# A change to a kernel

A Trainium2 kernel in Tile for eight cores. Each change is traced through the code before it is run; then its result is given, and at the end why.

## The inputs

From the reference program:

~~~python
kernel_name = 'mk_cond_resid_d4_seqx_r8_10d49c'
~~~

The reference program's inputs, by name, type and shape, before any split over the cores:

~~~text
x: bfloat16 [128, 32, 128]
cond_8: bfloat16 [128, 8]
L0_cond_skill_gate: bfloat16 [8, 128, 512]
L0_cond_skill_up: bfloat16 [8, 128, 512]
L0_cond_skill_down: bfloat16 [8, 512, 128]
L0_cond_shared_gate: bfloat16 [128, 512]
L0_cond_shared_up: bfloat16 [128, 512]
L0_cond_shared_down: bfloat16 [512, 128]
L1_cond_W_base: bfloat16 [128, 128]
L1_cond_b_base: bfloat16 [128]
L1_cond_As: bfloat16 [8, 16, 128]
L1_cond_Bs: bfloat16 [8, 128, 16]
L2_cond_weight: bfloat16 [8, 128, 128]
L2_cond_mask: bfloat16 [128, 128]
L2_cond_bias: bfloat16 [128]
L3_cond_W_up: bfloat16 [8, 256, 128]
L3_cond_b_up: bfloat16 [8, 256]
L3_cond_W_gate: bfloat16 [8, 256, 128]
L3_cond_b_gate: bfloat16 [8, 256]
L3_cond_W_down: bfloat16 [8, 128, 256]
L3_cond_b_down: bfloat16 [8, 128]
~~~

## The kernel

This version passes the check below.

~~~python
import concourse.bass as bass
from concourse import mybir
BF = mybir.dt.bfloat16
F32 = mybir.dt.float32
AF = mybir.ActivationFunctionType
OP = mybir.AluOpType
AX = mybir.AxisListType
E, G, B = 8, 4, 16
def input_shard_spec():
    a = ("core_a", "core_b", "hbm")
    return {"x": (a, None, None), "cond_8": (a, None)}
def kernel(tc, ins, outs):
    nc = tc.nc
    with tc.sbuf_pool(name="sb", bufs=1) as sb, tc.sbuf_pool(name="wk", bufs=3) as wk, \
            tc.psum_pool(name="pa", bufs=2) as pa, tc.psum_pool(name="pb", bufs=1) as pb:
        body(tc, nc, ins, outs, sb, wk, pa, pb)
def body(tc, nc, ins, outs, sb, wk, pa, pb):
    def T(name, shape, dt=BF):
        return sb.tile(shape, dt, name=name)
    cond = T("cond", [128, B, E])
    nc.sync.dma_start(out=cond[:], in_=ins["cond_8"][:, :].flatten().partition_broadcast(128).rearrange("p (b e) -> p b e", b=B))
    x = T("x", [128, G, 128])
    nc.scalar.dma_start(out=x[:], in_=ins["x"][:, :, :].rearrange("(g b) n d -> (b n) g d", g=G))
    sg, su = T("sg", [128, 512]), T("su", [128, 512])
    sd = T("sd", [128, 4, 128])
    nc.sync.dma_start(out=sg[:], in_=ins["L0_cond_shared_gate"][:, :])
    nc.scalar.dma_start(out=su[:], in_=ins["L0_cond_shared_up"][:, :])
    nc.sync.dma_start(out=sd[:], in_=ins["L0_cond_shared_down"][:, :].rearrange("(p c) d -> p c d", c=4))
    w2, mk = T("w2", [128, 8, 128]), T("mk", [128, 8, 128])
    nc.scalar.dma_start(out=w2[:], in_=ins["L2_cond_weight"][:, :, :].rearrange("g (l o) t -> (g l) o t", l=16))
    for g in range(E):
        (nc.sync if g % 2 else nc.scalar).dma_start(out=mk[16 * g:16 * g + 16], in_=ins["L2_cond_mask"][:, :].rearrange("(l o) t -> l o t", l=16))
    wb, as_, bs = T("wb", [128, 128]), T("as", [128, 128]), T("bs", [128, E, 16])
    nc.scalar.dma_start(out=wb[:], in_=ins["L1_cond_W_base"][:, :])
    nc.scalar.dma_start(out=as_[:], in_=ins["L1_cond_As"][:, :, :].rearrange("e r c -> (e r) c"))
    nc.sync.dma_start(out=bs[:], in_=ins["L1_cond_Bs"][:, :, :].rearrange("e o r -> o e r"))
    bb, b2 = T("bb", [128, 1]), T("b2", [128, 1])
    nc.sync.dma_start(out=bb[:], in_=ins["L1_cond_b_base"][:].unsqueeze(1))
    nc.sync.dma_start(out=b2[:], in_=ins["L2_cond_bias"][:].unsqueeze(1))
    bia = T("bia", [128, 640])
    nc.gpsimd.memset(bia[:], 0.0)
    nc.sync.dma_start(out=bia[0:128:16, 0:256], in_=ins["L3_cond_b_up"][:, :])
    nc.scalar.dma_start(out=bia[0:128:16, 256:512], in_=ins["L3_cond_b_gate"][:, :])
    nc.sync.dma_start(out=bia[0:128:16, 512:640], in_=ins["L3_cond_b_down"][:, :])
    w3u, w3g, w3d = T("w3u", [128, 16, 128]), T("w3g", [128, 16, 128]), T("w3d", [128, 8, 256])
    nc.scalar.dma_start(out=w3u[:], in_=ins["L3_cond_W_up"][:, :, :].rearrange("e (l h) d -> (e l) h d", l=16))
    nc.sync.dma_start(out=w3g[:], in_=ins["L3_cond_W_gate"][:, :, :].rearrange("e (l h) d -> (e l) h d", l=16))
    nc.scalar.dma_start(out=w3d[:], in_=ins["L3_cond_W_down"][:, :, :].rearrange("e (l k) h -> (e l) k h", l=16))
    eg = [T(f"eg{e}", [128, 512]) for e in range(E)]
    eu = [T(f"eu{e}", [128, 512]) for e in range(E)]
    ed = [T(f"ed{e}", [128, 4, 128]) for e in range(E)]
    for e in range(E):
        nc.sync.dma_start(out=eg[e][:], in_=ins["L0_cond_skill_gate"][e])
        nc.scalar.dma_start(out=eu[e][:], in_=ins["L0_cond_skill_up"][e])
        nc.sync.dma_start(out=ed[e][:], in_=ins["L0_cond_skill_down"][e].rearrange("(p c) d -> p c d", c=4))
    ident = T("ident", [128, 128])
    nc.gpsimd.memset(ident[:], 0.0)
    nc.gpsimd.affine_select(out=ident[:], in_=ident[:], compare_op=OP.not_equal, fill=1.0, base=0, pattern=[[-1, 128]], channel_multiplier=1)
    m8, dl = T("m8", [128, E], F32), T("dl", [128, 16], F32)
    nc.vector.tensor_reduce(out=m8[:], in_=ident[:].rearrange("p (e l) -> p e l", e=E), axis=AX.X, op=OP.add)
    nc.vector.tensor_reduce(out=dl[:], in_=ident[:].rearrange("p (e l) -> p l e", e=E), axis=AX.X, op=OP.add)
    rev = T("rev", [128, E], F32)
    nc.gpsimd.iota(rev[:], pattern=[[-1, E]], base=E, channel_multiplier=0, allow_small_or_imprecise_dtypes=True)
    def bc_e(t):
        return t.unsqueeze(2).broadcast_to([128, B, E])
    def bc_b(t):
        return t.unsqueeze(1).broadcast_to([128, B, E])
    tt = nc.vector.tensor_tensor
    def first_max(src, n):
        m, r = T(f"m{n}", [128, B], F32), T(f"r{n}", [128, B], F32)
        c, oh = T(f"c{n}", [128, B, E], F32), T(f"oh{n}", [128, B, E], F32)
        nc.vector.tensor_reduce(out=m[:], in_=src, axis=AX.X, op=OP.max)
        tt(out=c[:], in0=src, in1=bc_e(m[:]), op=OP.is_equal)
        tt(out=c[:], in0=c[:], in1=bc_b(rev[:]), op=OP.mult)
        nc.vector.tensor_reduce(out=r[:], in_=c[:], axis=AX.X, op=OP.max)
        tt(out=oh[:], in0=c[:], in1=bc_e(r[:]), op=OP.is_equal)
        return m, oh
    m1, oh1 = first_max(cond[:], 1)
    l2 = T("l2", [128, B, E], F32)
    nc.vector.scalar_tensor_tensor(out=l2[:], in0=oh1[:], scalar=-3.0e38, in1=cond[:], op0=OP.mult, op1=OP.add)
    m2, oh2 = first_max(l2[:], 2)
    df, th = T("df", [128, B], F32), T("th", [128, B], F32)
    tt(out=df[:], in0=m1[:], in1=m2[:], op=OP.subtract)
    nc.scalar.activation(out=th[:], in_=df[:], func=AF.Tanh, scale=0.5)
    wk1, wk2 = T("wk1", [128, B], F32), T("wk2", [128, B], F32)
    nc.vector.tensor_scalar(out=wk1[:], in0=th[:], scalar1=0.5, scalar2=0.5, op0=OP.mult, op1=OP.add)
    nc.vector.tensor_scalar(out=wk2[:], in0=th[:], scalar1=-0.5, scalar2=0.5, op0=OP.mult, op1=OP.add)
    def to_partition(src, name):
        t, o = T(name + "t", [128, B, E], F32), T(name, [128, B], F32)
        tt(out=t[:], in0=src, in1=bc_b(m8[:]), op=OP.mult)
        nc.vector.tensor_reduce(out=o[:], in_=t[:], axis=AX.X, op=OP.add)
        return o
    yc = to_partition(cond[:], "yc")
    oc = to_partition(oh1[:], "oc")
    def blockdiag(col, name):
        o = T(name, [128, 16, B])
        tt(out=o[:], in0=col[:].unsqueeze(1).broadcast_to([128, 16, B]), in1=dl[:].unsqueeze(2).broadcast_to([128, 16, B]), op=OP.mult)
        return o
    yb = blockdiag(yc, "yb")
    ob = blockdiag(oc, "ob")
    ohtok = T("ohtok", [128, B, 32])
    nc.gpsimd.tensor_copy(out=ohtok[:], in_=oc[:].unsqueeze(2).broadcast_to([128, B, 32]))
    yc2 = T("yc2", [128, B], F32)
    nc.vector.tensor_scalar(out=yc2[:], in0=yc[:], scalar1=2.0, scalar2=None, op0=OP.mult)
    xt = T("xt", [128, 512])
    pxt = pb.tile([128, 512], BF, name="pxt", tag="m")
    for g in range(G):
        nc.tensor.transpose(out=pxt[:, 128 * g:128 * g + 128], in_=x[:, g, :], identity=ident[:])
    nc.scalar.copy(out=xt[:], in_=pxt[:])
    dw = T("dw", [128, B, E], F32)
    tt(out=dw[:], in0=oh1[:], in1=bc_e(wk1[:]), op=OP.mult)
    dw2 = T("dw2", [128, B, E], F32)
    tt(out=dw2[:], in0=oh2[:], in1=bc_e(wk2[:]), op=OP.mult)
    tt(out=dw[:], in0=dw[:], in1=dw2[:], op=OP.add)
    yt = pb.tile([128, 512], F32, name="yt", tag="yt")
    nc.tensor.matmul(out=yt[:], lhsT=ident[:], rhs=xt[:], start=True, stop=False)
    def expert(gw, uw, dwn, xu, last):
        for c in range(4):
            pg = pa.tile([128, 512], F32, name="pg", tag="pg")
            pu = pa.tile([128, 512], F32, name="pu", tag="pu")
            nc.tensor.matmul(out=pg[:], lhsT=gw[:, c::4], rhs=xt[:], start=True, stop=True)
            nc.tensor.matmul(out=pu[:], lhsT=uw[:, c::4], rhs=xu, start=True, stop=True)
            ge = wk.tile([128, 512], BF, name="ge")
            nc.scalar.activation(out=ge[:], in_=pg[:], func=AF.Gelu_apprx_tanh)
            h = wk.tile([128, 512], BF, name="h")
            tt(out=h[:], in0=ge[:], in1=pu[:], op=OP.mult)
            nc.tensor.matmul(out=yt[:], lhsT=dwn[:, c, :], rhs=h[:], start=False, stop=last and c == 3)
    expert(sg, su, sd, xt[:], False)
    nc.gpsimd.tensor_tensor(out=w2[:], in0=w2[:], in1=mk[:], op=OP.mult)
    nc.gpsimd.tensor_tensor(out=wb[:], in0=wb[:], in1=ident[:], op=OP.add)
    m2t = T("m2t", [128, B, 16, 8])
    for q in range(4):
        p = pa.tile([128, 2, 16, B], F32, name="psel", tag="sel")
        for k in range(2):
            o = 2 * q + k
            nc.tensor.matmul(out=p[:, k], lhsT=w2[:, o, :], rhs=yb[:], start=True, stop=False)
            nc.tensor.matmul(out=p[:, k], lhsT=ident[:], rhs=ident[:, o::8].unsqueeze(2).broadcast_to([128, 16, B]), start=False, stop=True)
        nc.vector.tensor_copy(out=m2t[:, :, :, 2 * q:2 * q + 2].rearrange("p b l o -> p o l b"), in_=p[:])
    m2f = m2t[:].rearrange("p b l o -> p (b l o)")
    pt = T("pt", [128, B, 128])
    mt = T("mt", [128, B, 128])
    for q in range(4):
        p = pa.tile([128, 4, 128], F32, name="pp", tag="sel")
        nc.tensor.matmul(out=p[:], lhsT=bs[:].rearrange("p e r -> p (e r)"), rhs=m2f[:, 512 * q:512 * q + 512], start=True, stop=True)
        tt(out=pt[:, 4 * q:4 * q + 4], in0=p[:], in1=yc2[:, 4 * q:4 * q + 4].unsqueeze(2).broadcast_to([128, 4, 128]), op=OP.mult)
        p2 = pa.tile([128, 4, 128], F32, name="pm", tag="sel")
        nc.tensor.matmul(out=p2[:], lhsT=wb[:], rhs=m2f[:, 512 * q:512 * q + 512], start=True, stop=False)
        nc.tensor.matmul(out=p2[:], lhsT=as_[:], rhs=pt[:, 4 * q:4 * q + 4], start=False, stop=True)
        nc.scalar.copy(out=mt[:, 4 * q:4 * q + 4], in_=p2[:])
    pbias = pb.tile([128, B], F32, name="pbias", tag="m")
    for b in range(B):
        nc.tensor.matmul(out=pbias[:, b:b + 1], lhsT=m2t[:, b].rearrange("p l o -> p (l o)"), rhs=bb[:], start=True, stop=True)
    b3 = T("b3", [128, B], F32)
    tt(out=b3[:], in0=pbias[:], in1=b2[:].broadcast_to([128, B]), op=OP.add)
    wut = T("wut", [128, B, 16, 16])
    wgt = T("wgt", [128, B, 16, 16])
    wdt = T("wdt", [128, 2, B, 16, 8])
    for q in range(8):
        for w3, wt, eng in ((w3u, wut, 0), (w3g, wgt, 1)):
            p = pa.tile([128, 2, 16, B], F32, name="psel", tag="sel")
            for k in range(2):
                nc.tensor.matmul(out=p[:, k], lhsT=w3[:, 2 * q + k, :], rhs=ob[:], start=True, stop=True)
            dst = wt[:, :, :, 2 * q:2 * q + 2].rearrange("p b l o -> p o l b")
            if eng:
                nc.vector.tensor_copy(out=dst, in_=p[:])
            else:
                nc.scalar.copy(out=dst, in_=p[:])
    for q in range(8):
        c, k0 = q // 4, 2 * (q % 4)
        p = pa.tile([128, 2, 16, B], F32, name="psel", tag="sel")
        for k in range(2):
            nc.tensor.matmul(out=p[:, k], lhsT=w3d[:, k0 + k, 128 * c:128 * c + 128], rhs=ob[:], start=True, stop=True)
        dst = wdt[:, c, :, :, k0:k0 + 2].rearrange("p b l o -> p o l b")
        if q % 2:
            nc.vector.tensor_scalar(out=dst, in0=p[:], scalar1=0.5, scalar2=None, op0=OP.mult)
        else:
            nc.scalar.mul(out=dst, in_=p[:], mul=0.5)
    for e in range(E):
        xu = wk.tile([128, B, 32], BF, name="xu")
        nc.gpsimd.tensor_tensor(out=xu[:], in0=xt[:].rearrange("p (b n) -> p b n", b=B), in1=dw[:, :, e:e + 1].broadcast_to([128, B, 32]), op=OP.mult)
        expert(eg[e], eu[e], ed[e], xu[:].rearrange("p b n -> p (b n)"), e == E - 1)
    x1 = T("x1", [128, 512])
    every = [T(f"every{g}", [128, 8, 128]) for g in range(G)]
    for g in range(G):
        s = slice(128 * g, 128 * g + 128)
        nc.scalar.copy(out=x1[:, s], in_=yt[:, s])
        px3 = pa.tile([128, 4, 32], F32, name="px3", tag="sel")
        for j in range(4):
            nc.tensor.matmul(out=px3[:, j], lhsT=mt[:, 4 * g + j], rhs=x1[:, 128 * g + 32 * j:128 * g + 32 * j + 32], start=True, stop=True)
        x3 = wk.tile([128, 128], BF, name="x3")
        tt(out=x3[:].rearrange("p (b n) -> p b n", b=4), in0=px3[:], in1=b3[:, 4 * g:4 * g + 4].unsqueeze(2).broadcast_to([128, 4, 32]), op=OP.add)
        pug = pa.tile([128, 4, 128], F32, name="pug", tag="pg")
        for c in range(4):
            nc.tensor.matmul(out=pug[:, c], lhsT=bia[:, 128 * c:128 * c + 128], rhs=ohtok[:, 4 * g:4 * g + 4].rearrange("p b n -> p (b n)"), start=c == 0, stop=False, skip_group_check=True)
        for c in range(4):
            wt = wut if c < 2 else wgt
            for j in range(4):
                b = 4 * g + j
                nc.tensor.matmul(out=pug[:, c, 32 * j:32 * j + 32], lhsT=wt[:, b].rearrange("p l o -> p (l o)")[:, 128 * (c % 2):128 * (c % 2) + 128],
                                 rhs=x3[:, 32 * j:32 * j + 32], start=False, stop=c == 3 and j == 3, skip_group_check=True)
        t3 = wk.tile([128, 2, 128], BF, name="t3")
        nc.scalar.activation(out=t3[:], in_=pug[:, 0:2], func=AF.Tanh, scale=0.5)
        s3 = wk.tile([128, 2, 128], BF, name="s3")
        nc.vector.scalar_tensor_tensor(out=s3[:], in0=t3[:], scalar=1.0, in1=pug[:, 0:2], op0=OP.add, op1=OP.mult)
        h3 = wk.tile([128, 2, 128], BF, name="h3")
        tt(out=h3[:], in0=s3[:], in1=pug[:, 2:4], op=OP.mult)
        po = pa.tile([128, 128], F32, name="po", tag="pu")
        nc.tensor.matmul(out=po[:], lhsT=ohtok[:, 4 * g:4 * g + 4].rearrange("p b n -> p (b n)"), rhs=bia[:, 512:640], start=True, stop=False, skip_group_check=True)
        nc.tensor.matmul(out=po[:], lhsT=x3[:], rhs=ident[:], start=False, stop=False, skip_group_check=True)
        for c in range(2):
            for j in range(4):
                nc.tensor.matmul(out=po[32 * j:32 * j + 32], lhsT=h3[:, c, 32 * j:32 * j + 32], rhs=wdt[:, c, 4 * g + j].rearrange("p l o -> p (l o)"),
                                 start=False, stop=c == 1, skip_group_check=True)
        mine = wk.tile([128, 128], BF, name="mine")
        nc.scalar.copy(out=mine[:], in_=po[:])
        with tc.collective(replica_groups=[list(range(8))], shared_outs=[every[g][:]], sems=1) as cc:
            (recv,) = cc.sems
            cc.remote_dma_broadcast_einops(every[g][:], mine[:], remote_sem=recv, repeat="R p f -> S p R f")
            cc.wait_inc(recv, 16, acquire=[every[g][:]])
        nc.sync.dma_start(out=outs[0][:, :, :].rearrange("(r g b) n d -> g (b n) r d", r=8, g=G)[g], in_=every[g][:])
~~~

## The check

Each version is built for the chip and then run in the instruction-level simulator with its race detector on. The run must end, and the outputs must be finite and agree with the reference within bounds. A version can fail by a data race, a semaphore race, a deadlock, NaN or inf, wrong values, a read of memory that it has not written, or a refusal by the build. The simulator fills memory that was never written with NaN and refuses most reads of bytes that still belong to an earlier tile. Tile gives a tile its slot at its first write; tiles of one tag take their slots in the order in which the code first writes them, while other ready work may be reordered; a deadlock over slots is found when the kernel is built.

## Change 1, to the kernel above

~~~diff
--- before.py
+++ after.py
@@ -1,220 +1,314 @@
 import concourse.bass as bass
 from concourse import mybir
+from concourse.dve_ops import TENSOR_MUL_SAT
 BF = mybir.dt.bfloat16
 F32 = mybir.dt.float32
 AF = mybir.ActivationFunctionType
 OP = mybir.AluOpType
 AX = mybir.AxisListType
+ET = mybir.EngineType
 E, G, B = 8, 4, 16
+A8 = ("core_a", "core_b", "hbm")
 def input_shard_spec():
-    a = ("core_a", "core_b", "hbm")
-    return {"x": (a, None, None), "cond_8": (a, None)}
+    return {"x": (A8, None, None), "cond_8": (A8, None), "L3_cond_W_up": (A8, None, None),
+            "L3_cond_W_gate": (A8, None, None), "L3_cond_W_down": (A8, None, None)}
 def kernel(tc, ins, outs):
     nc = tc.nc
     with tc.sbuf_pool(name="sb", bufs=1) as sb, tc.sbuf_pool(name="wk", bufs=3) as wk, \
-            tc.psum_pool(name="pa", bufs=2) as pa, tc.psum_pool(name="pb", bufs=1) as pb:
-        body(tc, nc, ins, outs, sb, wk, pa, pb)
-def body(tc, nc, ins, outs, sb, wk, pa, pb):
+            tc.psum_pool(name="ps", bufs=1) as ps:
+        with tc.manual_schedule(engines={ET.PE, ET.Activation, ET.DVE, ET.Pool, ET.SP}):
+            body(tc, nc, ins, outs, sb, wk, ps)
+def body(tc, nc, ins, outs, sb, wk, ps):
+    pe, act, dve, pool, sp = nc.tensor, nc.scalar, nc.vector, nc.gpsimd, nc.sync
     def T(name, shape, dt=BF):
         return sb.tile(shape, dt, name=name)
-    cond = T("cond", [128, B, E])
-    nc.sync.dma_start(out=cond[:], in_=ins["cond_8"][:, :].flatten().partition_broadcast(128).rearrange("p (b e) -> p b e", b=B))
-    x = T("x", [128, G, 128])
-    nc.scalar.dma_start(out=x[:], in_=ins["x"][:, :, :].rearrange("(g b) n d -> (b n) g d", g=G))
-    sg, su = T("sg", [128, 512]), T("su", [128, 512])
-    sd = T("sd", [128, 4, 128])
-    nc.sync.dma_start(out=sg[:], in_=ins["L0_cond_shared_gate"][:, :])
-    nc.scalar.dma_start(out=su[:], in_=ins["L0_cond_shared_up"][:, :])
-    nc.sync.dma_start(out=sd[:], in_=ins["L0_cond_shared_down"][:, :].rearrange("(p c) d -> p c d", c=4))
+    def P(name, shape, tag, bufs, dt=F32):
+        return ps.tile(shape, dt, name=name, tag=tag, bufs=bufs)
+    def sel(name, shape, dt=F32):
+        return P(name, shape, "sel", 3, dt)
+    def mm(out, lhsT, rhs, start=True, stop=True, **k):
+        pe.matmul(out=out, lhsT=lhsT, rhs=rhs, start=start, stop=stop, **k)
+    cond = T("cond", [B, E])
+    sp.dma_start(out=cond[:], in_=ins["cond_8"][:, :])
+    x = T("x", [128, 4, 128])
+    sp.dma_start(out=x[:], in_=ins["x"][:, :, :].rearrange("b (q j) d -> (b q) j d", j=4))
+    act.preload_act_table(AF.Gelu_apprx_tanh)
+    wb, as_, bs = T("wb", [128, 128]), T("as", [128, 128]), T("bs", [128, E, 16])
+    act.dma_start(out=wb[:], in_=ins["L1_cond_W_base"][:, :])
+    act.dma_start(out=as_[:], in_=ins["L1_cond_As"][:, :, :].rearrange("e r c -> (e r) c"))
+    act.dma_start(out=bs[:], in_=ins["L1_cond_Bs"][:, :, :].rearrange("e o r -> o e r"))
+    sg, su, sd = T("sg", [128, 512]), T("su", [128, 512]), T("sd", [128, 4, 128])
+    sp.dma_start(out=sg[:], in_=ins["L0_cond_shared_gate"][:, :])
+    sp.dma_start(out=su[:], in_=ins["L0_cond_shared_up"][:, :])
+    sp.dma_start(out=sd[:], in_=ins["L0_cond_shared_down"][:, :].rearrange("(p c) d -> p c d", c=4))
     w2, mk = T("w2", [128, 8, 128]), T("mk", [128, 8, 128])
-    nc.scalar.dma_start(out=w2[:], in_=ins["L2_cond_weight"][:, :, :].rearrange("g (l o) t -> (g l) o t", l=16))
-    for g in range(E):
-        (nc.sync if g % 2 else nc.scalar).dma_start(out=mk[16 * g:16 * g + 16], in_=ins["L2_cond_mask"][:, :].rearrange("(l o) t -> l o t", l=16))
-    wb, as_, bs = T("wb", [128, 128]), T("as", [128, 128]), T("bs", [128, E, 16])
-    nc.scalar.dma_start(out=wb[:], in_=ins["L1_cond_W_base"][:, :])
-    nc.scalar.dma_start(out=as_[:], in_=ins["L1_cond_As"][:, :, :].rearrange("e r c -> (e r) c"))
-    nc.sync.dma_start(out=bs[:], in_=ins["L1_cond_Bs"][:, :, :].rearrange("e o r -> o e r"))
+    sp.dma_start(out=w2[:], in_=ins["L2_cond_weight"][:, :, :].rearrange("g (l o) t -> (g l) o t", l=16))
+    sp.dma_start(out=mk[:], in_=ins["L2_cond_mask"][:, :].rearrange("(l o) t -> l (o t)", l=16).unsqueeze(0).broadcast_to([8, 16, 1024]))
     bb, b2 = T("bb", [128, 1]), T("b2", [128, 1])
-    nc.sync.dma_start(out=bb[:], in_=ins["L1_cond_b_base"][:].unsqueeze(1))
-    nc.sync.dma_start(out=b2[:], in_=ins["L2_cond_bias"][:].unsqueeze(1))
-    bia = T("bia", [128, 640])
-    nc.gpsimd.memset(bia[:], 0.0)
-    nc.sync.dma_start(out=bia[0:128:16, 0:256], in_=ins["L3_cond_b_up"][:, :])
-    nc.scalar.dma_start(out=bia[0:128:16, 256:512], in_=ins["L3_cond_b_gate"][:, :])
-    nc.sync.dma_start(out=bia[0:128:16, 512:640], in_=ins["L3_cond_b_down"][:, :])
-    w3u, w3g, w3d = T("w3u", [128, 16, 128]), T("w3g", [128, 16, 128]), T("w3d", [128, 8, 256])
-    nc.scalar.dma_start(out=w3u[:], in_=ins["L3_cond_W_up"][:, :, :].rearrange("e (l h) d -> (e l) h d", l=16))
-    nc.sync.dma_start(out=w3g[:], in_=ins["L3_cond_W_gate"][:, :, :].rearrange("e (l h) d -> (e l) h d", l=16))
-    nc.scalar.dma_start(out=w3d[:], in_=ins["L3_cond_W_down"][:, :, :].rearrange("e (l k) h -> (e l) k h", l=16))
+    bia = T("bia", [E, 640])
+    w3u, w3g, w3d = T("w3u", [128, 2, 128]), T("w3g", [128, 2, 128]), T("w3d", [128, 256])
+    sp.dma_start(out=w3u[:], in_=ins["L3_cond_W_up"][0].rearrange("(c h) d -> h c d", c=2))
+    sp.dma_start(out=w3g[:], in_=ins["L3_cond_W_gate"][0].rearrange("(c h) d -> h c d", c=2))
+    sp.dma_start(out=w3d[:], in_=ins["L3_cond_W_down"][0])
     eg = [T(f"eg{e}", [128, 512]) for e in range(E)]
     eu = [T(f"eu{e}", [128, 512]) for e in range(E)]
     ed = [T(f"ed{e}", [128, 4, 128]) for e in range(E)]
     for e in range(E):
-        nc.sync.dma_start(out=eg[e][:], in_=ins["L0_cond_skill_gate"][e])
-        nc.scalar.dma_start(out=eu[e][:], in_=ins["L0_cond_skill_up"][e])
-        nc.sync.dma_start(out=ed[e][:], in_=ins["L0_cond_skill_down"][e].rearrange("(p c) d -> p c d", c=4))
-    ident = T("ident", [128, 128])
-    nc.gpsimd.memset(ident[:], 0.0)
-    nc.gpsimd.affine_select(out=ident[:], in_=ident[:], compare_op=OP.not_equal, fill=1.0, base=0, pattern=[[-1, 128]], channel_multiplier=1)
-    m8, dl = T("m8", [128, E], F32), T("dl", [128, 16], F32)
-    nc.vector.tensor_reduce(out=m8[:], in_=ident[:].rearrange("p (e l) -> p e l", e=E), axis=AX.X, op=OP.add)
-    nc.vector.tensor_reduce(out=dl[:], in_=ident[:].rearrange("p (e l) -> p l e", e=E), axis=AX.X, op=OP.add)
-    rev = T("rev", [128, E], F32)
-    nc.gpsimd.iota(rev[:], pattern=[[-1, E]], base=E, channel_multiplier=0, allow_small_or_imprecise_dtypes=True)
-    def bc_e(t):
-        return t.unsqueeze(2).broadcast_to([128, B, E])
-    def bc_b(t):
-        return t.unsqueeze(1).broadcast_to([128, B, E])
-    tt = nc.vector.tensor_tensor
-    def first_max(src, n):
-        m, r = T(f"m{n}", [128, B], F32), T(f"r{n}", [128, B], F32)
-        c, oh = T(f"c{n}", [128, B, E], F32), T(f"oh{n}", [128, B, E], F32)
-        nc.vector.tensor_reduce(out=m[:], in_=src, axis=AX.X, op=OP.max)
-        tt(out=c[:], in0=src, in1=bc_e(m[:]), op=OP.is_equal)
-        tt(out=c[:], in0=c[:], in1=bc_b(rev[:]), op=OP.mult)
-        nc.vector.tensor_reduce(out=r[:], in_=c[:], axis=AX.X, op=OP.max)
-        tt(out=oh[:], in0=c[:], in1=bc_e(r[:]), op=OP.is_equal)
-        return m, oh
-    m1, oh1 = first_max(cond[:], 1)
-    l2 = T("l2", [128, B, E], F32)
-    nc.vector.scalar_tensor_tensor(out=l2[:], in0=oh1[:], scalar=-3.0e38, in1=cond[:], op0=OP.mult, op1=OP.add)
-    m2, oh2 = first_max(l2[:], 2)
-    df, th = T("df", [128, B], F32), T("th", [128, B], F32)
-    tt(out=df[:], in0=m1[:], in1=m2[:], op=OP.subtract)
-    nc.scalar.activation(out=th[:], in_=df[:], func=AF.Tanh, scale=0.5)
-    wk1, wk2 = T("wk1", [128, B], F32), T("wk2", [128, B], F32)
-    nc.vector.tensor_scalar(out=wk1[:], in0=th[:], scalar1=0.5, scalar2=0.5, op0=OP.mult, op1=OP.add)
-    nc.vector.tensor_scalar(out=wk2[:], in0=th[:], scalar1=-0.5, scalar2=0.5, op0=OP.mult, op1=OP.add)
-    def to_partition(src, name):
-        t, o = T(name + "t", [128, B, E], F32), T(name, [128, B], F32)
-        tt(out=t[:], in0=src, in1=bc_b(m8[:]), op=OP.mult)
-        nc.vector.tensor_reduce(out=o[:], in_=t[:], axis=AX.X, op=OP.add)
-        return o
-    yc = to_partition(cond[:], "yc")
-    oc = to_partition(oh1[:], "oc")
-    def blockdiag(col, name):
-        o = T(name, [128, 16, B])
-        tt(out=o[:], in0=col[:].unsqueeze(1).broadcast_to([128, 16, B]), in1=dl[:].unsqueeze(2).broadcast_to([128, 16, B]), op=OP.mult)
-        return o
-    yb = blockdiag(yc, "yb")
-    ob = blockdiag(oc, "ob")
-    ohtok = T("ohtok", [128, B, 32])
-    nc.gpsimd.tensor_copy(out=ohtok[:], in_=oc[:].unsqueeze(2).broadcast_to([128, B, 32]))
+        sp.dma_start(out=eg[e][:], in_=ins["L0_cond_skill_gate"][e])
+        sp.dma_start(out=eu[e][:], in_=ins["L0_cond_skill_up"][e])
+        sp.dma_start(out=ed[e][:], in_=ins["L0_cond_skill_down"][e].rearrange("(p c) d -> p c d", c=4))
+    every3 = T("every3", [128, 8, 768])
+    every = [T(f"every{g}", [64, 8, 256]) for g in range(G)]
+    cctx = tc.collective(replica_groups=[list(range(8))], shared_outs=[every3[:]] + [t[:] for t in every], sems=5)
+    cc = cctx.__enter__()
+    ident, identf = T("ident", [128, 128]), T("identf", [B, B], F32)
+    pool.memset(ident[:], 0.0)
+    pool.affine_select(out=ident[:], in_=ident[:], compare_op=OP.not_equal, fill=1.0, base=0, pattern=[[-1, 128]], channel_multiplier=1)
+    tri = T("tri", [B, B])
+    pool.memset(tri[:], 32.0)
+    pool.affine_select(out=tri[:], in_=tri[:], compare_op=OP.is_ge, fill=0.0, base=0, pattern=[[1, B]], channel_multiplier=-1)
+    iot = T("iot", [B, E], F32)
+    pool.iota(iot[:], pattern=[[1, E]], base=0, channel_multiplier=0, allow_small_or_imprecise_dtypes=True)
+    base = T("base", [1, E])
+    pool.iota(base[:], pattern=[[512, E]], base=-32, channel_multiplier=0, allow_small_or_imprecise_dtypes=True)
+    one, c32 = T("one", [1, B]), T("c32", [B, 1])
+    pool.memset(one[:], 1.0)
+    pool.memset(c32[:], 32.0)
+    id768 = T("id768", [B, B], F32)
+    pool.tensor_scalar(out=id768[:], in0=ident[0:B, 0:B], scalar1=768.0, scalar2=None, op0=OP.mult)
+    pool.tensor_copy(out=identf[:], in_=ident[0:B, 0:B])
+    xs = T("xs", [128, E, 512])
+    pool.memset(xs[:, :, 0:32], 0.0)
+    pool.dma_start(out=bb[:], in_=ins["L1_cond_b_base"][:].unsqueeze(1))
+    pool.dma_start(out=b2[:], in_=ins["L2_cond_bias"][:].unsqueeze(1))
+    pool.dma_start(out=bia[:, 0:256], in_=ins["L3_cond_b_up"][:, :])
+    pool.dma_start(out=bia[:, 256:512], in_=ins["L3_cond_b_gate"][:, :])
+    pool.dma_start(out=bia[:, 512:640], in_=ins["L3_cond_b_down"][:, :])
+    dl = T("dl", [128, 16], F32)
+    dve.tensor_reduce(out=dl[:], in_=ident[:].rearrange("p (e l) -> p l e", e=E), axis=AX.X, op=OP.add)
+    mx, mi = T("mx", [B, E]), T("mi", [B, E], mybir.dt.uint32)
+    dve.max(out=mx[:], in_=cond[:])
+    dve.max_index(out=mi[:], in_max=mx[:], in_values=cond[:])
+    df, th, w12 = T("df", [B, 1], F32), T("th", [B, 1], F32), T("w12", [B, 2], F32)
+    dve.tensor_tensor(out=df[:], in0=mx[:, 0:1], in1=mx[:, 1:2], op=OP.subtract)
+    mif = T("mif", [B, 2], F32)
+    dve.tensor_copy(out=mif[:], in_=mi[:, 0:2])
+    act.activation(out=th[:], in_=df[:], func=AF.Tanh, scale=0.5)
+    oh = T("oh", [B, 2, E])
+    dve.tensor_tensor(out=oh[:], in0=iot[:].unsqueeze(1).broadcast_to([B, 2, E]), in1=mif[:].unsqueeze(2).broadcast_to([B, 2, E]), op=OP.is_equal)
+    i16 = ident[0:B, 0:B]
+    pyc = sel("pyc", [128, B])
+    crep = T("crep", [B, E, 16])
+    pool.tensor_copy(out=crep[:], in_=cond[:].unsqueeze(2).broadcast_to([B, E, 16]))
+    mm(pyc[:], crep[:].rearrange("b e l -> b (e l)"), i16)
+    pcum = sel("pcum", [B, E])
+    mm(pcum[:], one[:], base[:], stop=False)
+    mm(pcum[:], tri[:], oh[:, 0], start=False, stop=False)
+    mm(pcum[:], tri[:], oh[:, 1], start=False)
+    posf, junk = T("posf", [B, 2], F32), T("junk", [B, 2, E], F32)
+    for k in range(2):
+        dve.scalar_tensor_tensor(out=junk[:, k], in0=pcum[:], scalar=1.0, in1=oh[:, k], op0=OP.mult, op1=OP.mult, accum_out=posf[:, k:k + 1])
+    prow = sel("prow", [1, 56])
+    mm(prow[:, 40:56], mif[:, 0:1], id768[:])
+    mm(prow[:, 32:40], c32[:], oh[:, 0], stop=False)
+    mm(prow[:, 32:40], c32[:], oh[:, 1], start=False)
+    for k in range(2):
+        mm(prow[:, B * k:B * k + B], posf[:, k:k + 1], identf[:])
+    idx = T("idx", [1, 56], mybir.dt.int32)
+    dve.tensor_copy(out=idx[:, 0:32], in_=prow[:, 0:32])
+    dve.tensor_scalar(out=idx[:, 32:40], in0=prow[:, 32:40], scalar1=32.0, scalar2=None, op0=OP.max)
+    dve.tensor_copy(out=idx[:, 40:56], in_=prow[:, 40:56])
+    def regs(engine, lo, hi, top):
+        return nc.values_load_multi_w_load_instructions(idx[0:1, lo:hi], engines=[engine], min_val=0, max_val=top,
+                                                        skip_runtime_bounds_check_because="slots and counts are computed above and bounded by 8 regions of 512 columns")[1]
+    xt = T("xt", [128, 512])
+    pxt = P("pxt", [128, 4, 128], "px3", 1, BF)
+    for j in range(4):
+        pe.transpose(out=pxt[:, j], in_=x[:, j, :], identity=ident[:])
+    act.copy(out=xt[:].rearrange("p (q j) -> p j q", j=4), in_=pxt[:])
+    posv = regs(ET.DVE, 0, 32, 4064)
+    xsf = xs[:].rearrange("p e n -> p (e n)")
+    for k in range(2):
+        for b in range(B):
+            dve.tensor_copy(out=xsf[:, bass.ds(posv[B * k + b], 32)], in_=xt[:, 32 * b:32 * b + 32])
+    shp, moved = {}, {}
+    for nm, et, eng in (("pe", ET.PE, pe), ("act", ET.Activation, act), ("dve", ET.DVE, dve)):
+        n = regs(et, 32, 40, 512)
+        shp[nm] = [eng.shape_register(e) for e in range(E)]
+        moved[nm] = [eng.move_shape(shp[nm][4 * h:4 * h + 4], [[(1, v)] for v in n[4 * h:4 * h + 4]]) for h in range(2)]
+    pos0 = regs(ET.PE, 0, 16, 4064)
+    dve.tensor_scalar(out=w12[:, 0:1], in0=th[:], scalar1=0.5, scalar2=0.5, op0=OP.mult, op1=OP.add)
+    dve.tensor_scalar(out=w12[:, 1:2], in0=th[:], scalar1=-0.5, scalar2=0.5, op0=OP.mult, op1=OP.add)
+    yb = T("yb", [128, 16, B])
+    dve.tensor_tensor(out=yb[:], in0=pyc[:].unsqueeze(1).broadcast_to([128, 16, B]), in1=dl[:].unsqueeze(2).broadcast_to([128, 16, B]), op=OP.mult)
     yc2 = T("yc2", [128, B], F32)
-    nc.vector.tensor_scalar(out=yc2[:], in0=yc[:], scalar1=2.0, scalar2=None, op0=OP.mult)
-    xt = T("xt", [128, 512])
-    pxt = pb.tile([128, 512], BF, name="pxt", tag="m")
-    for g in range(G):
-        nc.tensor.transpose(out=pxt[:, 128 * g:128 * g + 128], in_=x[:, g, :], identity=ident[:])
-    nc.scalar.copy(out=xt[:], in_=pxt[:])
-    dw = T("dw", [128, B, E], F32)
-    tt(out=dw[:], in0=oh1[:], in1=bc_e(wk1[:]), op=OP.mult)
-    dw2 = T("dw2", [128, B, E], F32)
-    tt(out=dw2[:], in0=oh2[:], in1=bc_e(wk2[:]), op=OP.mult)
-    tt(out=dw[:], in0=dw[:], in1=dw2[:], op=OP.add)
-    yt = pb.tile([128, 512], F32, name="yt", tag="yt")
-    nc.tensor.matmul(out=yt[:], lhsT=ident[:], rhs=xt[:], start=True, stop=False)
-    def expert(gw, uw, dwn, xu, last):
-        for c in range(4):
-            pg = pa.tile([128, 512], F32, name="pg", tag="pg")
-            pu = pa.tile([128, 512], F32, name="pu", tag="pu")
-            nc.tensor.matmul(out=pg[:], lhsT=gw[:, c::4], rhs=xt[:], start=True, stop=True)
-            nc.tensor.matmul(out=pu[:], lhsT=uw[:, c::4], rhs=xu, start=True, stop=True)
-            ge = wk.tile([128, 512], BF, name="ge")
-            nc.scalar.activation(out=ge[:], in_=pg[:], func=AF.Gelu_apprx_tanh)
-            h = wk.tile([128, 512], BF, name="h")
-            tt(out=h[:], in0=ge[:], in1=pu[:], op=OP.mult)
-            nc.tensor.matmul(out=yt[:], lhsT=dwn[:, c, :], rhs=h[:], start=False, stop=last and c == 3)
-    expert(sg, su, sd, xt[:], False)
-    nc.gpsimd.tensor_tensor(out=w2[:], in0=w2[:], in1=mk[:], op=OP.mult)
-    nc.gpsimd.tensor_tensor(out=wb[:], in0=wb[:], in1=ident[:], op=OP.add)
-    m2t = T("m2t", [128, B, 16, 8])
-    for q in range(4):
-        p = pa.tile([128, 2, 16, B], F32, name="psel", tag="sel")
+    act.mul(out=yc2[:], in_=pyc[:], mul=2.0)
+    pool.tensor_tensor(out=w2[:], in0=w2[:], in1=mk[:], op=OP.mult)
+    pool.tensor_tensor(out=wb[:], in0=wb[:], in1=ident[:], op=OP.add)
+    yt = P("yt", [128, 512], "px3", 1)
+    mm(yt[:], ident[:], xt[:], stop=False)
+    hsh = []
+    for c in range(4):
+        pg, pu = P("pg", [128, 512], "pg", 2), P("pu", [128, 512], "pu", 2)
+        mm(pg[:], sg[:, c::4], xt[:])
+        mm(pu[:], su[:, c::4], xt[:])
+        ge = wk.tile([128, 512], BF, name="ge")
+        act.activation(out=ge[:], in_=pg[:], func=AF.Gelu_apprx_tanh)
+        h = wk.tile([128, 512], BF, name="h")
+        dve.tensor_tensor(out=h[:], in0=ge[:], in1=pu[:], op=OP.mult)
+        hsh.append(h)
+        if c:
+            mm(yt[:], sd[:, c - 1, :], hsh[c - 1][:], start=False, stop=False)
+    pw = sel("pw", [128, 2, B])
+    for k in range(2):
+        mm(pw[:, k], w12[:, k:k + 1].broadcast_to([B, 128]), identf[:])
+    wk12 = T("wk12", [128, 2, B], F32)
+    act.copy(out=wk12[:], in_=pw[:])
+    poh = sel("poh", [E, B])
+    mm(poh[:], oh[:, 0], i16)
+    ohtok = T("ohtok", [E, B, 32])
+    act.copy(out=ohtok[:], in_=poh[:].unsqueeze(2).broadcast_to([E, B, 32]))
+    mm(yt[:], sd[:, 3, :], hsh[3][:], start=False, stop=True)
+    xb = T("xb", [128, 512])
+    act.copy(out=xb[:], in_=yt[:])
+    mine3 = T("mine3", [128, 768])
+    p3 = sel("p3", [128, 6, 128], BF)
+    for c in range(2):
+        pe.transpose(out=p3[:, c], in_=w3u[:, c], identity=ident[:])
+        pe.transpose(out=p3[:, 2 + c], in_=w3g[:, c], identity=ident[:])
+        pe.transpose(out=p3[:, 4 + c], in_=w3d[:, 128 * c:128 * c + 128], identity=ident[:])
+    act.copy(out=mine3[:, 0:512], in_=p3[:, 0:4])
+    act.mul(out=mine3[:, 512:768], in_=p3[:, 4:6], mul=0.5)
+    cc.remote_dma_broadcast_einops(every3[:], mine3[:], remote_sem=cc.sems[4], repeat="R p f -> S p R f")
+    m2t, pt = T("m2t", [128, B, 16, 8]), T("pt", [128, B, 128])
+    mt, mtw = T("mt", [128, B, 128]), T("mtw", [128, 2, B, 128])
+    m2f = m2t[:].rearrange("p b l o -> p (b l o)")
+    def m2_piece(q):
+        p = sel("psel", [128, 2, 16, B])
         for k in range(2):
             o = 2 * q + k
-            nc.tensor.matmul(out=p[:, k], lhsT=w2[:, o, :], rhs=yb[:], start=True, stop=False)
-            nc.tensor.matmul(out=p[:, k], lhsT=ident[:], rhs=ident[:, o::8].unsqueeze(2).broadcast_to([128, 16, B]), start=False, stop=True)
-        nc.vector.tensor_copy(out=m2t[:, :, :, 2 * q:2 * q + 2].rearrange("p b l o -> p o l b"), in_=p[:])
-    m2f = m2t[:].rearrange("p b l o -> p (b l o)")
-    pt = T("pt", [128, B, 128])
-    mt = T("mt", [128, B, 128])
+            mm(p[:, k], w2[:, o, :], yb[:], stop=False)
+            mm(p[:, k], ident[:], ident[:, o::8].unsqueeze(2).broadcast_to([128, 16, B]), start=False)
+        act.copy(out=m2t[:, :, :, 2 * q:2 * q + 2].rearrange("p b l o -> p o l b"), in_=p[:])
+    def pt_piece(q):
+        p = sel("pp", [128, 4, 128])
+        mm(p[:], bs[:].rearrange("p e r -> p (e r)"), m2f[:, 512 * q:512 * q + 512])
+        dve.tensor_tensor(out=pt[:, 4 * q:4 * q + 4], in0=p[:], in1=yc2[:, 4 * q:4 * q + 4].unsqueeze(2).broadcast_to([128, 4, 128]), op=OP.mult)
+    def mt_piece(q):
+        p = sel("pm", [128, 4, 128])
+        mm(p[:], wb[:], m2f[:, 512 * q:512 * q + 512], stop=False)
+        mm(p[:], as_[:], pt[:, 4 * q:4 * q + 4], start=False)
+        act.copy(out=mt[:, 4 * q:4 * q + 4], in_=p[:])
+        for k in range(2):
+            pool.tensor_tensor(out=mtw[:, k, 4 * q:4 * q + 4], in0=mt[:, 4 * q:4 * q + 4], in1=wk12[:, k, 4 * q:4 * q + 4].unsqueeze(2).broadcast_to([128, 4, 128]), op=OP.mult)
+    px = {}
+    def px_piece(q):
+        if q == 0:
+            px[0] = P("px3", [128, B, 32], "px3", 1)
+            mm(px[0][:], ident[:], b2[:].broadcast_to([128, 512]), stop=False, skip_group_check=True)
+        for b in range(4 * q, 4 * q + 4):
+            mm(px[0][:, b], m2t[:, b].rearrange("p l o -> p (l o)"), bb[:].broadcast_to([128, 32]), start=False, stop=False, skip_group_check=True)
+            mm(px[0][:, b], mt[:, b], xb[:, 32 * b:32 * b + 32], start=False, stop=False, skip_group_check=True)
+    fill = {1: [lambda: m2_piece(0)], 2: [lambda: m2_piece(1)], 3: [lambda: m2_piece(2)], 5: [lambda: m2_piece(3)]}
     for q in range(4):
-        p = pa.tile([128, 4, 128], F32, name="pp", tag="sel")
-        nc.tensor.matmul(out=p[:], lhsT=bs[:].rearrange("p e r -> p (e r)"), rhs=m2f[:, 512 * q:512 * q + 512], start=True, stop=True)
-        tt(out=pt[:, 4 * q:4 * q + 4], in0=p[:], in1=yc2[:, 4 * q:4 * q + 4].unsqueeze(2).broadcast_to([128, 4, 128]), op=OP.mult)
-        p2 = pa.tile([128, 4, 128], F32, name="pm", tag="sel")
-        nc.tensor.matmul(out=p2[:], lhsT=wb[:], rhs=m2f[:, 512 * q:512 * q + 512], start=True, stop=False)
-        nc.tensor.matmul(out=p2[:], lhsT=as_[:], rhs=pt[:, 4 * q:4 * q + 4], start=False, stop=True)
-        nc.scalar.copy(out=mt[:, 4 * q:4 * q + 4], in_=p2[:])
-    pbias = pb.tile([128, B], F32, name="pbias", tag="m")
+        fill[7 + 2 * q] = [lambda q=q: pt_piece(q)]
+        fill[8 + 2 * q] = [lambda q=q: mt_piece(q)]
+        fill[16 + q] = [lambda q=q: px_piece(q)]
+    ys = T("ys", [128, E * 512])
+    hx, py = {}, {}
+    def down(i):
+        e, c = divmod(i, 4)
+        r = shp["pe"][e]
+        if c == 0:
+            py[e] = sel("py", [128, 512])
+        mm(py[e][:].shape_from_register(r), ed[e][:, c, :], hx.pop(i)[:].shape_from_register(r), start=c == 0, stop=c == 3)
+        if c == 3:
+            a = shp["act"][e]
+            act.activation(out=ys[:, 512 * e:512 * e + 512].shape_from_register(a), in_=py[e][:].shape_from_register(a), func=AF.Copy)
+    LAG = 3
+    for i in range(4 * E):
+        e, c = divmod(i, 4)
+        r, a, d = shp["pe"][e], shp["act"][e], shp["dve"][e]
+        pg, pu = P("pg", [128, 512], "pg", 2), P("pu", [128, 512], "pu", 2)
+        xe = xs[:, e].shape_from_register(r)
+        mm(pg[:].shape_from_register(r), eg[e][:, c::4], xe)
+        mm(pu[:].shape_from_register(r), eu[e][:, c::4], xe)
+        ge = wk.tile([128, 512], BF, name="ge")
+        act.activation(out=ge[:].shape_from_register(a), in_=pg[:].shape_from_register(a), func=AF.Gelu_apprx_tanh)
+        h = wk.tile([128, 512], BF, name="hx", bufs=8)
+        dve.custom_op(TENSOR_MUL_SAT, out=h[:].shape_from_register(d), in0=ge[:].shape_from_register(d),
+                      in1=pu[:].shape_from_register(d), s0=3.3e38, s1=-3.3e38)
+        hx[i] = h
+        if i >= LAG:
+            down(i - LAG)
+        for f in fill.get(i, []):
+            f()
+    for i in range(4 * E - LAG, 4 * E):
+        down(i)
+    cc.wait_inc(cc.sems[4], 16, acquire=[every3[:]])
+    e3 = every3[:].rearrange("p r f -> p (r f)")
+    ws = [T(f"ws{b}", [128, 6, 128]) for b in range(B)]
+    ev, ep = regs(ET.DVE, 40, 56, 5376), regs(ET.Pool, 40, 56, 5376)
     for b in range(B):
-        nc.tensor.matmul(out=pbias[:, b:b + 1], lhsT=m2t[:, b].rearrange("p l o -> p (l o)"), rhs=bb[:], start=True, stop=True)
-    b3 = T("b3", [128, B], F32)
-    tt(out=b3[:], in0=pbias[:], in1=b2[:].broadcast_to([128, B]), op=OP.add)
-    wut = T("wut", [128, B, 16, 16])
-    wgt = T("wgt", [128, B, 16, 16])
-    wdt = T("wdt", [128, 2, B, 16, 8])
-    for q in range(8):
-        for w3, wt, eng in ((w3u, wut, 0), (w3g, wgt, 1)):
-            p = pa.tile([128, 2, 16, B], F32, name="psel", tag="sel")
-            for k in range(2):
-                nc.tensor.matmul(out=p[:, k], lhsT=w3[:, 2 * q + k, :], rhs=ob[:], start=True, stop=True)
-            dst = wt[:, :, :, 2 * q:2 * q + 2].rearrange("p b l o -> p o l b")
-            if eng:
-                nc.vector.tensor_copy(out=dst, in_=p[:])
-            else:
-                nc.scalar.copy(out=dst, in_=p[:])
-    for q in range(8):
-        c, k0 = q // 4, 2 * (q % 4)
-        p = pa.tile([128, 2, 16, B], F32, name="psel", tag="sel")
-        for k in range(2):
-            nc.tensor.matmul(out=p[:, k], lhsT=w3d[:, k0 + k, 128 * c:128 * c + 128], rhs=ob[:], start=True, stop=True)
-        dst = wdt[:, c, :, :, k0:k0 + 2].rearrange("p b l o -> p o l b")
-        if q % 2:
-            nc.vector.tensor_scalar(out=dst, in0=p[:], scalar1=0.5, scalar2=None, op0=OP.mult)
+        if b % 4 == 3:
+            pool.tensor_copy(out=ws[b][:].rearrange("p c f -> p (c f)"), in_=e3[:, bass.ds(ep[b], 768)])
         else:
-            nc.scalar.mul(out=dst, in_=p[:], mul=0.5)
-    for e in range(E):
-        xu = wk.tile([128, B, 32], BF, name="xu")
-        nc.gpsimd.tensor_tensor(out=xu[:], in0=xt[:].rearrange("p (b n) -> p b n", b=B), in1=dw[:, :, e:e + 1].broadcast_to([128, B, 32]), op=OP.mult)
-        expert(eg[e], eu[e], ed[e], xu[:].rearrange("p b n -> p (b n)"), e == E - 1)
-    x1 = T("x1", [128, 512])
-    every = [T(f"every{g}", [128, 8, 128]) for g in range(G)]
+            dve.tensor_copy(out=ws[b][:].rearrange("p c f -> p (c f)"), in_=e3[:, bass.ds(ev[b], 768)])
+    z, x3, pug, s3, h3 = T("z", [128, B, 32]), {}, {}, {}, {}
+    def ohg(g):
+        return ohtok[:, 4 * g:4 * g + 4].rearrange("p b n -> p (b n)")
+    def st_x(g):
+        for b in range(4 * g, 4 * g + 4):
+            dve.tensor_copy(out=z[:, b], in_=ys[:, bass.ds(posv[B + b], 32)])
+        for b in range(4 * g, 4 * g + 4):
+            mm(px[0][:, b], mtw[:, 0, b], ys[:, bass.ds(pos0[b], 32)], start=False, stop=False, skip_group_check=True)
+        for b in range(4 * g, 4 * g + 4):
+            mm(px[0][:, b], mtw[:, 1, b], z[:, b], start=False, stop=b == 15, skip_group_check=True)
+        x3[g] = T(f"x3_{g}", [128, 128])
+        act.copy(out=x3[g][:], in_=px[0][:, 4 * g:4 * g + 4])
+    def st_up(g):
+        pug[g] = P("pug", [128, 4, 128], "pg", 2)
+        for c in range(4):
+            mm(pug[g][:, c], bia[:, 128 * c:128 * c + 128], ohg(g), start=c == 0, stop=False, skip_group_check=True)
+        for c in range(4):
+            for j in range(4):
+                mm(pug[g][:, c, 32 * j:32 * j + 32], ws[4 * g + j][:, c], x3[g][:, 32 * j:32 * j + 32], start=False, stop=c == 3 and j == 3, skip_group_check=True)
+        t3 = wk.tile([128, 2, 128], BF, name="t3")
+        act.activation(out=t3[:], in_=pug[g][:, 0:2], func=AF.Tanh, scale=0.5)
+        s3 = wk.tile([128, 2, 128], BF, name="s3")
+        dve.scalar_tensor_tensor(out=s3[:], in0=t3[:], scalar=1.0, in1=pug[g][:, 0:2], op0=OP.add, op1=OP.mult)
+        h3[g] = wk.tile([128, 2, 128], BF, name="h3")
+        dve.tensor_tensor(out=h3[g][:], in0=s3[:], in1=pug[g][:, 2:4], op=OP.mult)
+    def st_down(g):
+        pd = sel("pd", [128, 128])
+        for j in range(4):
+            for c in range(2):
+                mm(pd[:, 32 * j:32 * j + 32], ws[4 * g + j][:, 4 + c], h3[g][:, c, 32 * j:32 * j + 32], start=j == 0 and c == 0, stop=j == 3 and c == 1, skip_group_check=True)
+        od = wk.tile([128, 128], BF, name="od")
+        act.copy(out=od[:], in_=pd[:])
+        pf = P("pf", [64, 2, 128], "pu", 2)
+        for t in range(2):
+            mm(pf[:, t], x3[g][:, t::2], ident[:], start=t == 0, stop=False, skip_group_check=True)
+            mm(pf[:, t], ohg(g)[:, t::2], bia[:, 512:640], start=False, stop=False, skip_group_check=True)
+        for t in range(2):
+            mm(pf[:, t], od[:, t::2], ident[:], start=False, stop=t == 1, skip_group_check=True)
+        mine = wk.tile([64, 256], BF, name="mine")
+        act.copy(out=mine[:], in_=pf[:])
+        cc.remote_dma_broadcast_einops(every[g][:], mine[:], remote_sem=cc.sems[g], repeat="R p f -> S p R f")
+    st_x(0)
+    st_x(1)
+    st_up(0)
+    st_x(2)
+    st_up(1)
+    st_down(0)
+    st_x(3)
+    st_up(2)
+    st_down(1)
+    st_up(3)
+    st_down(2)
+    st_down(3)
     for g in range(G):
-        s = slice(128 * g, 128 * g + 128)
-        nc.scalar.copy(out=x1[:, s], in_=yt[:, s])
-        px3 = pa.tile([128, 4, 32], F32, name="px3", tag="sel")
-        for j in range(4):
-            nc.tensor.matmul(out=px3[:, j], lhsT=mt[:, 4 * g + j], rhs=x1[:, 128 * g + 32 * j:128 * g + 32 * j + 32], start=True, stop=True)
-        x3 = wk.tile([128, 128], BF, name="x3")
-        tt(out=x3[:].rearrange("p (b n) -> p b n", b=4), in0=px3[:], in1=b3[:, 4 * g:4 * g + 4].unsqueeze(2).broadcast_to([128, 4, 32]), op=OP.add)
-        pug = pa.tile([128, 4, 128], F32, name="pug", tag="pg")
-        for c in range(4):
-            nc.tensor.matmul(out=pug[:, c], lhsT=bia[:, 128 * c:128 * c + 128], rhs=ohtok[:, 4 * g:4 * g + 4].rearrange("p b n -> p (b n)"), start=c == 0, stop=False, skip_group_check=True)
-        for c in range(4):
-            wt = wut if c < 2 else wgt
-            for j in range(4):
-                b = 4 * g + j
-                nc.tensor.matmul(out=pug[:, c, 32 * j:32 * j + 32], lhsT=wt[:, b].rearrange("p l o -> p (l o)")[:, 128 * (c % 2):128 * (c % 2) + 128],
-                                 rhs=x3[:, 32 * j:32 * j + 32], start=False, stop=c == 3 and j == 3, skip_group_check=True)
-        t3 = wk.tile([128, 2, 128], BF, name="t3")
-        nc.scalar.activation(out=t3[:], in_=pug[:, 0:2], func=AF.Tanh, scale=0.5)
-        s3 = wk.tile([128, 2, 128], BF, name="s3")
-        nc.vector.scalar_tensor_tensor(out=s3[:], in0=t3[:], scalar=1.0, in1=pug[:, 0:2], op0=OP.add, op1=OP.mult)
-        h3 = wk.tile([128, 2, 128], BF, name="h3")
-        tt(out=h3[:], in0=s3[:], in1=pug[:, 2:4], op=OP.mult)
-        po = pa.tile([128, 128], F32, name="po", tag="pu")
-        nc.tensor.matmul(out=po[:], lhsT=ohtok[:, 4 * g:4 * g + 4].rearrange("p b n -> p (b n)"), rhs=bia[:, 512:640], start=True, stop=False, skip_group_check=True)
-        nc.tensor.matmul(out=po[:], lhsT=x3[:], rhs=ident[:], start=False, stop=False, skip_group_check=True)
-        for c in range(2):
-            for j in range(4):
-                nc.tensor.matmul(out=po[32 * j:32 * j + 32], lhsT=h3[:, c, 32 * j:32 * j + 32], rhs=wdt[:, c, 4 * g + j].rearrange("p l o -> p (l o)"),
-                                 start=False, stop=c == 1, skip_group_check=True)
-        mine = wk.tile([128, 128], BF, name="mine")
-        nc.scalar.copy(out=mine[:], in_=po[:])
-        with tc.collective(replica_groups=[list(range(8))], shared_outs=[every[g][:]], sems=1) as cc:
-            (recv,) = cc.sems
-            cc.remote_dma_broadcast_einops(every[g][:], mine[:], remote_sem=recv, repeat="R p f -> S p R f")
-            cc.wait_inc(recv, 16, acquire=[every[g][:]])
-        nc.sync.dma_start(out=outs[0][:, :, :].rearrange("(r g b) n d -> g (b n) r d", r=8, g=G)[g], in_=every[g][:])
+        cc.wait_inc(cc.sems[g], 16, acquire=[every[g][:]])
+    cctx.__exit__(None, None, None)
+    for g in range(G):
+        sp.dma_start(out=outs[0][:, :, :].rearrange("(r g b) (n t) d -> g (b n) r (t d)", r=8, g=G, t=2)[g], in_=every[g][:])
~~~

### Trace

1. The hunks, in order.
 - Header: `TENSOR_MUL_SAT`, `ET`, and L3 weights sharded one expert per core.
 - Pools: one PSUM pool `ps`, tags `sel` (3), `px3` (1), `pg` (2), `pu` (2). The body runs under `manual_schedule`.
 - Loads: `cond` is [16,8], `x` is (b q) j d, `mk` comes in one DMA, `bia` is [8,640], `w3*` are per core.
 - Collective: one context over `every3` and four `every[g]`, five semaphores.
 - Routing: `max`/`max_index`, `pcum`, `posf`, `prow`, `idx`, registers.
 - Scatter of `xt` into `xs`; expert loop with register shapes; results in `ys`.
 - The M2/pt/mt pieces move into the loop as `fill`; `px[0]` accumulates the L1/L2 result.
 - L3: weights exchanged, selected into `ws[b]`, then `st_x`, `st_up`, `st_down`.
 - Output: 64 partitions with token pairs.

2. PSUM space. 3+1+2+2 = 8 tiles, each at most one bank: `pg` is 512 fp32 = 2048 B, and `p3` is 6·128·2 = 1536 B. Eight banks exist; it fits exactly.

3. SBUF. Large items per partition: experts 24 KiB, `xs` 8, `ys` 8, `every3` 12, `every` 16, `ws` 24, `m2t`+`pt`+`mt`+`mtw` 20. The sum is 112 KiB, and the rest is tens of KiB. This is far from the limit.

4. Input order. `x` partition p = (b,q), so token = 4p+j. `pxt[:, j]` holds x[:, j] transposed, and the copy writes `xt` viewed as `p (q j) -> p j q`, so column 4p+j receives it. `xt` is in token order.

5. Slots of routed tokens. Is `pcum` exact and correct? `tri[p,b]` keeps 32 where b−p ≥ 0, so the matmul gives 32 × inclusive count; `base` is 512e−32. The first user of expert 0 gets −32+32 = 0; the sixteenth of expert 7 gets 3552+512 = 4064, matching `max_val`. In bf16, 3552 = 111·32 needs seven bits, so `base` is exact. One batch never names an expert twice, as `max_index` yields two places, so a count is at most 16 and a region of 512 suffices.

6. `prow` in one bank. Its groups run one after another: 40:56, then 32:40 as a start/accumulate pair, then 0:16 and 16:32. The Trainium skill's PSUM page states that `first_mm` clears bits and not data. The 32:40 pair has no other start between its two matmuls, so the second adds to the first, and since a start clears no data, earlier columns survive. `prow[:,40:56]` is 768·index, at most 5376, and 5376+768 = 6144 = 8·768, the width of `e3`.

7. Could an expert with no token read unwritten memory? `idx[32:40]` is max(32·count, 32), so its shape is 32 columns, and `pool.memset(xs[:, :, 0:32], 0.0)` wrote them. With count n, columns 0 to 32n are written by the 32 copies at `posv`. `pg`, `pu`, `ge`, `hx`, `py` and `ys` all use the same count, from registers loaded on PE, Activation and DVE. `ys` is later read only at assigned positions. No unwritten byte is reached.

8. Slots of `sel`. First writes go `pyc`, `pcum`, `prow`, `pw`, `poh`, `p3`. `pw` needs one of the first three freed: `pyc` is read by `yb` and `yc2`, both before the shared expert's work in their queues. `pcum` is read by `posf`, `prow` by `idx`. All precede.

9. In the loop, `py[e]` is first written at i = 4e+3 and its ACT read comes at i = 4e+6. At i=7 `py[1]` and `pp` are written, at 8 `pm`, at 9 the next `pp`. Must that last tile take the slot of `py[1]`, which PE finishes at i=10? If slots turned strictly, PE would block itself. Allocation is from the free pool, so `pp` at 9 takes a slot freed by the DVE read of the first `pp`, at i=7. Once ACT has read the previous `py`, at most one slot is `py`'s and two can serve the pieces. No cycle is shown.

10. Other slots. `hx` has 8 and needs about LAG+1 = 4. The shared `h` has 3: the fourth write needs `hsh[0]` read, and that matmul is issued at c=1. `px3` passes `pxt`, `yt`, `px[0]`: `xt` and `xb` copies precede `px_piece(0)` at i=16. `pug` alternates in `pg`, and `pug[2]` follows the reads of `pug[0]`. These close.

11. Cross-engine start. PE waits for `crep` (Pool), `oh` and `posf` (DVE); DVE waits for `prow`, then for `xt` from ACT. ACT's `th` needs only `df`, and its `xt` copy needs transposes that PE issues after `prow`. No edge runs backward. `ys`, `mt` and `wk12` are written earlier than read.

12. Accumulation in `px[0]`. A start over all 512 columns with `b2`, then `bb` and `mt·xb` for each b, then two weighted terms. ACT reads columns of group 0 before PE writes those of group 1. Is that a bank conflict? Tile orders same-bank accesses of two engines within a tensor, so a wait separates them. A synchronised read of a partial sum is allowed by the PSUM page. No second `start` touches this bank, so bits stay set.

13. Values. The old code scaled x by the routing weight on the up side only, which is linear, so scaling the expert's output through `mtw` is equal. `xb` has x plus the shared expert. The clamp at ±3.3e38 alters no ordinary product. Up/gate chunks 0:2 and 2:4 match the bias columns. `p3[4+c]` is scaled by 0.5 as before. `pd` is [d, token], `od[:, t::2]` times identity gives [64,128], and `pf` has one start, so t=1's first write finds clear bits and overwrites. The output view `(n t)` with t=2 agrees.

14. The collective. `every3` slot r comes from core r, with expert r under the same spec as `x`. One broadcast per semaphore, each awaited at 16, as one broadcast on one semaphore was before. All cores send `mine3` before waiting on `sems[4]`, and all groups before the last waits. Each `every` tile has its own memory, so no earlier tile's bytes are met. Output DMAs follow `acquire`.

15. Legality. Pool reads no PSUM: `crep`, `w2`, `mtw` and `ws` copies are SBUF. DVE takes one PSUM tensor at a time (`pcum`+`oh`, `ge`+`pu`). Matmul pairs are fp32/fp32 or bf16/bf16. Some shapes differ though element counts agree: `mk` 128·8·128 against 8·16·1024, `mine3[:,0:512]` against [128,4,128], `x3` against [128,4,32]. The Trainium skill does not say whether the builder takes them; nor does it give register counts (DVE holds 32 positions, then 16 offsets). The bodies of `TENSOR_MUL_SAT` and `move_shape` are left out.

16. Weighing. No printed line leads to a race, a hang or a wrong number. The riskiest access is the register-shaped read of `xs`, closed by the memset of the first 32 columns with the `max` of 32. Builder refusal over shapes or registers remains the main doubt. A pass is forecast.

Verdict before the run: it passes the check (chance of passing: 77 in 100).

### Result

The version deadlocked.

~~~text
concourse.bass_interp.DeadlockException: Deadlock detected!
Tile every3_187 (needed by I-189, InstRemoteDMABroadcastHostgenTriggerAnt from kernel.py::63) is waiting for a slot of tag 'every3' (without tag= or offset=, a tile's tag is its name) of pool 'sb' (bufs=1); all of that tag's slots are held by every3_183.
If the tiles on a line above must be live at the same time, raise bufs= for their tag or give some of them another tag.
Core 0, ins I-190, InstRegisterAlu from kernel.py::63 deadlocked waiting for instruction I-189, InstRemoteDMABroadcastHostgenTriggerAnt from kernel.py::63 to start in instruction I-190
Core 0, ins I-193, InstMemset from kernel.py::65 deadlocked waiting for instruction I-190, InstRegisterAlu from kernel.py::63 to start in instruction I-193
Core 0, ins I-196, InstRegisterMove from kernel.py::66 deadlocked waiting for instruction I-193, InstMemset from kernel.py::65 to start in instruction I-196
Core 0, ins I-194, InstTensorScalarAffineSelect from kernel.py::66 deadlocked waiting for instruction I-193, InstMemset from kernel.py::65 to complete in instruction I-194
Core 0, ins I-194, InstTensorScalarAffineSelect from kernel.py::66 deadlocked waiting for instruction I-196, InstRegisterMove from kernel.py::66 to start in instruction I-194
Core 0, ins I-198, InstMemset from kernel.py::68 deadlocked waiting for instruction I-194, InstTensorScalarAffineSelect from kernel.py::66 to start in instruction I-198
Core 0, ins I-199, InstTensorScalarAffineSelect from kernel.py::69 deadlocked waiting for instruction I-198, InstMemset from kernel.py::68 to complete in instruction I-199
Core 0, ins I-201, InstIota from kernel.py::71 deadlocked waiting for instruction I-199, InstTensorScalarAffineSelect from kernel.py::69 to start in instruction I-201
Core 0, ins I-203, InstIota from kernel.py::73 deadlocked waiting for instruction I-201, InstIota from kernel.py::71 to start in instruction I-203
Core 0, ins I-206, InstMemset from kernel.py::75 d
~~~

## Trying a fix

The message says that `every3_187` waits for a slot of tag 'every3' in pool 'sb' (bufs=1), held by `every3_183`. Untagged tiles take their name as tag. `T("every3", [128, 8, 768])` has that name, and `T(f"every{g}", [64, 8, 256])` makes it again at g = 3. The numbers fit: 183 is the weight tile, 184 to 186 are g = 0 to 2, and 187 is g = 3. Both are in `shared_outs`, so entering the collective on line 63 needs both at once, while the weight tile is used much later. I-189 cannot start, and Pool's line 65 memset queues behind it. The printed message is cut after I-203's line. Step 14 assumed separate memory. The repair can supply a distinct tag; renaming the weight tile changes one line and leaves the four outputs alike. No other printed name in `sb` repeats.

~~~diff
--- before.py
+++ after.py
@@ -58,5 +58,5 @@
         sp.dma_start(out=eu[e][:], in_=ins["L0_cond_skill_up"][e])
         sp.dma_start(out=ed[e][:], in_=ins["L0_cond_skill_down"][e].rearrange("(p c) d -> p c d", c=4))
-    every3 = T("every3", [128, 8, 768])
+    every3 = T("everyw", [128, 8, 768])
     every = [T(f"every{g}", [64, 8, 256]) for g in range(G)]
     cctx = tc.collective(replica_groups=[list(range(8))], shared_outs=[every3[:]] + [t[:] for t in every], sems=5)
~~~

The weight tile gets a tag of its own, so all five shared tiles can be live at line 63 and Pool goes on to its memset. The cost is one more slot: at most 12 KiB per partition, which the SBUF total already counted. Both tiles keep their shapes and readers. The remaining risk is a fault that this early stop hid, in the register-shaped accesses, the `sel` slots or the later exchange. A pass is likely. Chance of passing: 77 in 100.

The patched version passed the check.

The run confirms the cause and the rename: with a tag of its own the weight tile coexists with the four output tiles, and the check passes, though the patched version was not run on a chip. The patch cures the fault, adds no order and gives up no part of the change.

## Why change 1 failed

A tile made without `tag=` or `offset=` takes its name as its tag, a rule that the message itself prints, and `bufs=1` gives a tag one slot. With `bufs=1`, two tiles of one pool, made without `offset=`, that must be live together therefore need different tags (different names, where no `tag=` is given), or a larger `bufs=` for the tag that they share. Before the change `every0` to `every3` were made once each, and the large exchange tile did not exist, so no tag of `sb` was asked for twice.

On a chip. The build stops while the instructions are being ordered, so no program exists and nothing reaches a chip.

The trace in hindsight. Step 14 went wrong with "Each `every` tile has its own memory, so no earlier tile's bytes are met." It took separate Python variables for separate slots. Writing out the f-string for g = 0 to 3 and comparing it with the literal in the line just above would have shown the clash.

Step 3 made the same assumption. It added 12 KiB for `every3` and 16 KiB for the four `every` tiles, whereas one tag takes the larger of its tiles, so the failing version's sum was 108 KiB. The patched version does need the 112 KiB of that step, still far from the limit.

Steps 8 to 10 walked the slots of the PSUM tags and of `wk`, but no step listed the tags of `sb`. Step 11's "No edge runs backward." fell too: the wait for the slot made early Pool work depend on the `ws[b]` copies that come later, four of them on Pool itself. Step 16's "No printed line leads to a race, a hang or a wrong number." fell with it. Its main doubt, a refusal over shapes or registers, did not come true: the patched version keeps those lines and passes. The arithmetic of steps 2, 5 and 6 holds.

To carry over. When a change adds a tile to a pool with `bufs=1` whose tags default to names, expand every f-string name and compare it with the literal names. Two equal names are one slot, and a collective listing both tiles in `shared_outs` needs both at once.
